# GNN kernel: carried-sum work for the weighted-sum layer moved inside the pooled loop of `first_layers`, with looser gather pacing and reordered tail sides in `gathered_layer`

A Trainium2 kernel in raw Bass, reviewed for correctness before it was run.

## The reference

~~~python
import numpy as np
import jax
import jax.numpy as jnp
def _softmax(x, axis=-1):
    return jax.nn.softmax(x, axis=axis)
def _gelu(x):
    return jax.nn.gelu(x, approximate=True)
def _silu(x):
    return jax.nn.silu(x)
def _sigmoid(x):
    return jax.nn.sigmoid(x)
def _layernorm(x, axis=-1, eps=1e-05):
    m = jnp.mean(x, axis=axis, keepdims=True)
    v = jnp.var(x, axis=axis, keepdims=True)
    return (x - m) / jnp.sqrt(v + eps)
def _scatter_add(tgt, idx, src, axis=0):
    return tgt.at[idx].add(src)
def _segment_sum(src, seg, n):
    return jax.ops.segment_sum(src, seg, n)
kernel_name = 'mk_gnn_preln_d4_gnn_r8_049a5c'
def setup_inputs(seed: int=0):
    np.random.seed(seed)
    _w = jnp.asarray
    def _rec_inputs():
        import jax
        import jax.numpy as jnp
        _gk = jax.random.key(seed)
        x = -0.000202 + 1 * jax.random.normal(jax.random.fold_in(_gk, 1), (12500, 64), jnp.float32)
        _s = jax.random.randint(jax.random.fold_in(_gk, 2), (200000,), 0, 12500, jnp.int32)
        _d = jax.random.randint(jax.random.fold_in(_gk, 3), (200000,), 0, 12500, jnp.int32)
        _loop = jnp.arange(12500, dtype=jnp.int32)
        src = jnp.concatenate([_s, _d, _loop])
        dst = jnp.concatenate([_d, _s, _loop])
        _o = jnp.argsort(dst, stable=True)
        src = src[_o]
        dst = dst[_o]
        edge_attr_32 = -5.16925e-05 + 1.00005 * jax.random.normal(jax.random.fold_in(_gk, 13), (412500, 32), jnp.float32)
        edge_type_8 = jax.random.randint(jax.random.fold_in(_gk, 15), (412500,), 0, 8, jnp.int32)
        edge_weight1 = 0.000109407 + 1.00012 * jax.random.normal(jax.random.fold_in(_gk, 16), (412500, 1), jnp.float32)
        return (x, src, dst, edge_attr_32, edge_type_8, edge_weight1)
    x, src, dst, edge_attr_32, edge_type_8, edge_weight1 = _rec_inputs()
    def _L0_gnn_setup():
        import jax, jax.numpy as jnp
        import numpy as np
        N_NODES = 12500
        N_EDGES = 156250
        D_IN = 64
        D_OUT = 64
        key = jax.random.key(seed)
        k_h, k_e, k_src, k_dst, k_w, k_b = jax.random.split(key, 6)
        h = jax.random.normal(k_h, (N_NODES, D_IN), dtype=jnp.float32)
        e = jax.random.normal(k_e, (N_EDGES, 1), dtype=jnp.float32)
        src = jax.random.randint(k_src, (N_EDGES,), 0, N_NODES, dtype=jnp.int64)
        dst = jax.random.randint(k_dst, (N_EDGES,), 0, N_NODES, dtype=jnp.int64)
        W = jax.random.normal(k_w, (D_OUT, D_IN), dtype=jnp.float32) / np.sqrt(D_IN)
        b = jax.random.normal(k_b, (D_OUT,), dtype=jnp.float32) * 0.01
        return {'h': h, 'e': e, 'src': src, 'dst': dst, 'W': W, 'b': b}
    _L0_gnn_all = _L0_gnn_setup()
    _L0_gnn_in = {k: v for k, v in _L0_gnn_all.items() if k in ('W', 'b')}
    del _L0_gnn_all
    def _L1_gnn_setup():
        import jax, jax.numpy as jnp
        import numpy as np
        N_NODES = 12500
        N_EDGES = 400000
        EDGE_OUT = 32
        HID = 128
        NODE_OUT = 64
        N_GRAPHS = 16
        key = jax.random.key(seed)
        ks = jax.random.split(key, 9)
        x = jax.random.normal(ks[0], (N_NODES, 64), dtype=jnp.float32)
        edge_index = jax.random.randint(ks[1], (2, N_EDGES), 0, N_NODES, dtype=jnp.int64)
        edge_attr = jax.random.normal(ks[2], (N_EDGES, EDGE_OUT), dtype=jnp.float32)
        u = jax.random.normal(ks[3], (N_GRAPHS, 1), dtype=jnp.float32)
        batch = jnp.sort(jax.random.randint(ks[4], (N_NODES,), 0, N_GRAPHS, dtype=jnp.int64))
        d_in = 3 * EDGE_OUT + 1
        W1 = jax.random.normal(ks[5], (d_in, HID), dtype=jnp.float32) / np.sqrt(d_in)
        b1 = jnp.zeros((HID,), dtype=jnp.float32)
        W2 = jax.random.normal(ks[6], (HID, NODE_OUT), dtype=jnp.float32) / np.sqrt(HID)
        b2 = jnp.zeros((NODE_OUT,), dtype=jnp.float32)
        return {'x': x, 'edge_index': edge_index, 'edge_attr': edge_attr, 'u': u, 'batch': batch, 'W1': W1, 'b1': b1, 'W2': W2, 'b2': b2}
    _L1_gnn_all = _L1_gnn_setup()
    _L1_gnn_in = {k: v for k, v in _L1_gnn_all.items() if k in ('u', 'W1', 'b1', 'W2', 'b2')}
    del _L1_gnn_all
    def _L2_gnn_setup():
        import jax, jax.numpy as jnp
        import numpy as np
        N_NODES = 6250
        N_EDGES = 100000
        FEAT_DIM = 64
        NUM_RELS = 8
        key = jax.random.key(seed)
        k1, k2, k3, k4, k5 = jax.random.split(key, 5)
        features = jax.random.normal(k1, (N_NODES, FEAT_DIM), dtype=jnp.float32)
        limit = np.sqrt(2.0) * np.sqrt(6.0 / (FEAT_DIM + FEAT_DIM))
        weight_r = jax.random.uniform(k2, (NUM_RELS, FEAT_DIM, FEAT_DIM), dtype=jnp.float32, minval=-limit, maxval=limit)
        src = jax.random.randint(k3, (N_EDGES,), 0, N_NODES, dtype=jnp.int64 if jax.config.jax_enable_x64 else jnp.int32)
        dst = jax.random.randint(k4, (N_EDGES,), 0, N_NODES, dtype=src.dtype)
        etype = jax.random.randint(k5, (N_EDGES,), 0, NUM_RELS, dtype=src.dtype)
        return {'features': features, 'weight_r': weight_r, 'src': src, 'dst': dst, 'etype': etype}
    _L2_gnn_all = _L2_gnn_setup()
    _L2_gnn_in = {k: v for k, v in _L2_gnn_all.items() if k in ('weight_r',)}
    del _L2_gnn_all
    def _L3_gnn_setup():
        import jax, jax.numpy as jnp
        import numpy as np
        N_NODES = 6250
        N_EDGES = 200000
        D_FEAT = 64
        NEG_SLOPE = 0.2
        key = jax.random.key(seed)
        k1, k2, k3, k4, k5 = jax.random.split(key, 5)
        z = jax.random.normal(k1, (N_NODES, D_FEAT), dtype=jnp.float32)
        attn_l = jax.random.normal(k2, (D_FEAT,), dtype=jnp.float32) * 0.1
        attn_r = jax.random.normal(k3, (D_FEAT,), dtype=jnp.float32) * 0.1
        src = jax.random.randint(k4, (N_EDGES,), 0, N_NODES, dtype=jnp.int32)
        dst = jax.random.randint(k5, (N_EDGES,), 0, N_NODES, dtype=jnp.int32)
        return {'z': z, 'attn_l': attn_l, 'attn_r': attn_r, 'src': src, 'dst': dst}
    _L3_gnn_all = _L3_gnn_setup()
    _L3_gnn_in = {k: v for k, v in _L3_gnn_all.items() if k in ('attn_l', 'attn_r')}
    del _L3_gnn_all
    return {'x': x, 'src': src, 'dst': dst, 'edge_attr_32': edge_attr_32, 'edge_type_8': edge_type_8, 'edge_weight1': edge_weight1, 'L0_gnn_W': _L0_gnn_in['W'], 'L0_gnn_b': _L0_gnn_in['b'], 'L1_gnn_u': _L1_gnn_in['u'], 'L1_gnn_W1': _L1_gnn_in['W1'], 'L1_gnn_b1': _L1_gnn_in['b1'], 'L1_gnn_W2': _L1_gnn_in['W2'], 'L1_gnn_b2': _L1_gnn_in['b2'], 'L2_gnn_weight_r': _L2_gnn_in['weight_r'], 'L3_gnn_attn_l': _L3_gnn_in['attn_l'], 'L3_gnn_attn_r': _L3_gnn_in['attn_r']}
def reference(x, src, dst, edge_attr_32, edge_type_8, edge_weight1, L0_gnn_W, L0_gnn_b, L1_gnn_u, L1_gnn_W1, L1_gnn_b1, L1_gnn_W2, L1_gnn_b2, L2_gnn_weight_r, L3_gnn_attn_l, L3_gnn_attn_r):
    import jax
    import jax.numpy as jnp
    def _L0_gnn_ref(h, e, src, dst, W, b):
        import jax, jax.numpy as jnp
        import numpy as np
        N_NODES = 12500
        N_EDGES = 156250
        D_IN = 64
        D_OUT = 64
        m = h[src] * e
        ft = jax.ops.segment_sum(m, dst, num_segments=N_NODES)
        return ft @ W.T + b
    def _L1_gnn_ref(x, edge_index, edge_attr, u, batch, W1, b1, W2, b2):
        import jax, jax.numpy as jnp
        import numpy as np
        N_NODES = 12500
        N_EDGES = 400000
        EDGE_OUT = 32
        HID = 128
        NODE_OUT = 64
        N_GRAPHS = 16
        N = x.shape[0]
        row = edge_index[0]
        seg_sum = jax.ops.segment_sum(edge_attr, row, num_segments=N)
        seg_max = jax.ops.segment_max(edge_attr, row, num_segments=N)
        cnt = jax.ops.segment_sum(jnp.ones((edge_attr.shape[0], 1), edge_attr.dtype), row, num_segments=N)
        seg_mean = seg_sum / jnp.maximum(cnt, 1.0)
        seg_max = jnp.where(cnt > 0, seg_max, 0.0)
        h = jnp.concatenate([seg_sum, seg_max, seg_mean, u[batch]], axis=1)
        h = jax.nn.relu(h @ W1 + b1)
        return h @ W2 + b2
    def _L2_gnn_ref(features, weight_r, src, dst, etype):
        import jax, jax.numpy as jnp
        import numpy as np
        N_NODES = 6250
        N_EDGES = 100000
        FEAT_DIM = 64
        NUM_RELS = 8
        N, D = features.shape
        c = 0.2
        deg = jax.ops.segment_sum(jnp.ones(dst.shape, dtype=features.dtype), dst, num_segments=N)
        hw = jnp.einsum('nd,rdf->rnf', features, weight_r)
        msg = hw[etype, src] / deg[dst][:, None]
        M = jax.ops.segment_sum(msg, dst, num_segments=N)
        updated = jax.nn.relu(c * features + (1.0 - c) * M)
        return jnp.where((deg > 0)[:, None], updated, features)
    def _L3_gnn_ref(z, attn_l, attn_r, src, dst):
        import jax, jax.numpy as jnp
        import numpy as np
        N_NODES = 6250
        N_EDGES = 200000
        D_FEAT = 64
        NEG_SLOPE = 0.2
        n = z.shape[0]
        el = z @ attn_l
        er = z @ attn_r
        e = jax.nn.leaky_relu(el[src] + er[dst], negative_slope=NEG_SLOPE)
        m = jax.ops.segment_max(e, dst, num_segments=n)
        ex = jnp.exp(e - m[dst])
        den = jax.ops.segment_sum(ex, dst, num_segments=n)
        a = ex / den[dst]
        msg = z[src] * a[:, None]
        rst = jax.ops.segment_sum(msg, dst, num_segments=n)
        return jax.nn.elu(rst)
    edge_index = jnp.stack([src, dst])
    batch0 = jnp.zeros((12500,), jnp.int32)
    h = jnp.maximum(_layernorm(x, axis=-1), 0.0)
    x = x + _L0_gnn_ref(h, edge_weight1, src, dst, L0_gnn_W, L0_gnn_b)
    h = jnp.maximum(_layernorm(x, axis=-1), 0.0)
    x = x + _L1_gnn_ref(h, edge_index, edge_attr_32, L1_gnn_u, batch0, L1_gnn_W1, L1_gnn_b1, L1_gnn_W2, L1_gnn_b2)
    h = jnp.maximum(_layernorm(x, axis=-1), 0.0)
    x = x + _L2_gnn_ref(h, L2_gnn_weight_r, src, dst, edge_type_8)
    h = jnp.maximum(_layernorm(x, axis=-1), 0.0)
    x = x + _L3_gnn_ref(h, L3_gnn_attn_l, L3_gnn_attn_r, src, dst)
    return x
_drawn_inputs = setup_inputs
def setup_inputs(seed=0):
    import zlib
    import numpy as np
    out = dict(_drawn_inputs(seed))
    spreads = {'L1_gnn_b1': (0.0, 0.528), 'L1_gnn_b2': (0.0, 0.305)}
    factors = {'L0_gnn_b': 21.99, 'L1_gnn_u': 5.281, 'L3_gnn_attn_l': 8.0, 'L3_gnn_attn_r': 8.0}
    for name, (base, spread) in spreads.items():
        noise = np.random.default_rng([zlib.crc32(name.encode()), seed]).standard_normal(out[name].shape)
        drawn = base * np.exp(spread * noise) if base else spread * noise
        out[name] = jnp.asarray(drawn.astype(out[name].dtype))
    for name, factor in factors.items():
        out[name] = (out[name] * factor).astype(out[name].dtype)
    return out
~~~

## The kernel before

This version passed the check below.

Parts that the change does not touch are left out, as marked.

~~~python
import concourse.bass as bass
from concourse import mybir
from contextlib import ExitStack
P = 128
D = 64
A = 32
HID = 128
LOW = -1.7e38
F32 = mybir.dt.float32
BF16 = mybir.dt.bfloat16
F8 = mybir.dt.float8e4
I32 = mybir.dt.int32
I16 = mybir.dt.int16
U8 = mybir.dt.uint8
ALU = mybir.AluOpType
ACT = mybir.ActivationFunctionType
AX = mybir.AxisListType.X
class Steps:
    def __init__(self, engine, sem):
        self.engine, self.sem, self.count = engine, sem, 0
    def done(self, instruction):
        self.count += 1
        instruction.then_inc(self.sem, 1)
        self.engine.wait_ge(self.sem, self.count)
def build(nc, x, src, dst, etype, weight, attr, W0, b0, u, W1, b1, W2, b2, Wr, attn_l, attn_r, out, L):
    J = src.shape[1]
    NCH = J // L
    EP = P * J
    N = out.shape[0]
    HT = x.shape[0] // P
    NP = HT * P
    R = Wr.shape[0]
    TG = 7
    NG = HT // TG
    HL = L // 2
    FM = D + 2
    WAYS = 4
    assert NCH % 6 == 0 and HT % TG == 0 and L % WAYS == 0 and NP > N and NP < 2 ** 15 and WAYS * HT <= 512
    h_table = nc.dram_tensor("h_table", [NP, D], F32, kind="Internal").ap()
    rel_table = nc.dram_tensor("rel_table", [R * NP, D], F32, kind="Internal").ap()
    att_table = nc.dram_tensor("att_table", [NP, D + 1], F32, kind="Internal").ap()
    rel_index = nc.dram_tensor("rel_index", [P, J], I32, kind="Internal").ap()
    er_table = nc.dram_tensor("er_table", [NP, 1], F32, kind="Internal").ap()
    er_start = nc.dram_tensor("er_start", [EP + NP, 1], F32, kind="Internal").ap()
    scan_wsum = nc.dram_tensor("scan_wsum", [EP + 1, D], F32, kind="Internal").ap()
    scan_pool = nc.dram_tensor("scan_pool", [EP + 1, D], F32, kind="Internal").ap()
    scan_rel = nc.dram_tensor("scan_rel", [EP + 1, D], F32, kind="Internal").ap()
    scan_att = nc.dram_tensor("scan_att", [EP + 1, FM], F32, kind="Internal").ap()
    by_src = nc.dram_tensor("by_src", [EP + 2, A + 1], F32, kind="Internal").ap()
    key_rows = nc.dram_tensor("key_rows", [NCH, 2 * P, L], I16, kind="Internal").ap()
    low_rows = nc.dram_tensor("low_rows", [NCH, P, L], U8, kind="Internal").ap()
    ctx = ExitStack()
    with ctx:
        def sb(name, shape, dt=F32, c=ctx):
            return c.enter_context(nc.sbuf_tensor(name, shape, dt))
        def ps(name, shape, dt=F32, c=ctx):
            return c.enter_context(nc.psum_tensor(name, shape, dt))
        phase_sems = []
        def semaphore(name, c=None):
            if c is None:
                return ctx.enter_context(nc.semaphore(name))
            phase_sems.append(c.enter_context(nc.semaphore(name)))
# ... lines 63 to 88 left out
        TP = 2 * TG
        NPC = HT // TP
# ... lines 91 to 113 left out
        H = sb("H", [P, HT, D])
        early = ExitStack()
        wt_all = sb("wt_all", [P, J], c=early)
        lead = dict(rows=[sb(f"lead_rows{s}", [P, L, D], c=early) for s in range(2)],
                    gathered=[semaphore(f"lead_gathered{s}") for s in range(2)])
# ... lines 119 to 124 left out
        with ExitStack() as c:
# ... lines 126 to 131 left out
            s_types, s_index = semaphore("types_loaded", c), semaphore("index_ready", c)
            s_x = [semaphore(f"x_loaded{n}", c) for n in range(NPC)]
            s_made, s_filled, s_steps, s_var, s_root, s_h, s_table = (
                semaphore(n, c) for n in
# ... lines 136 to 149 left out
            def _(dve):
                nc.vector.memset(zero_row[:], 0.0).then_inc(s_filled, 1)
                nc.vector.memset(zeros[:], 0.0).then_inc(s_filled, 1)
                nc.vector.memset(sentinel[:, 0:A + 1], -1.0).then_inc(s_filled, 1)
                nc.vector.memset(sentinel[:, A + 1:], -2.0).then_inc(s_filled, 1)
                steps = Steps(dve, s_steps)
                norm = GroupNorm(dve, steps, square, s_var, s_root, X0, H0)
                for g in range(NG + 1):
                    if g < NG:
                        dve.wait_ge(s_x[g // 2], 16)
                        norm.centre(g)
                    if g >= 1:
                        norm.scale(g - 1, tiles(H0, g - 1)).then_inc(s_h, 1)
                nc.vector.memset(src_all[:, J:], 0)
                dve.wait_ge(s_types, 80)
                nc.vector.scalar_tensor_tensor(types[:], src_all[:, 0:J], float(R), types[:], ALU.mult, ALU.add).then_inc(s_index, 1)
                dve.wait_ge(s_made, 5)
                nc.vector.tensor_copy(iota_b[:], iota_i[:])
# ... lines 168 to 180 left out
            def _(sp):
                piece = lambda a, n: a.rearrange("(h p) d -> p h d", p=P)[:, n * TP:(n + 1) * TP, :]
                for n in range(NPC):
                    sp.dma_start(X0[:, n * TP:(n + 1) * TP, :], piece(x, n)).then_inc(s_x[n], 16)
                sp.wait_ge(s_filled, 4)
                for rows in (scan_wsum, scan_pool, scan_rel):
# ... lines 187 to 191 left out
                for n in range(NPC):
                    sp.wait_ge(s_h, 2 * n + 2)
                    sp.dma_start(piece(h_table, n), H0[:, n * TP:(n + 1) * TP, :]).then_inc(s_table, 16)
                sp.wait_ge(s_table, 16 * (7 + NPC + 1))
        def gathered_layer(kind, table, width, rows_out, c0, c1, index, counts=None, pooled=False, weights=None,
                           carried=None):
            F = FM if kind == "att" else D
            NAME = f"{kind}{c0}"
            NC = c1 - c0
            SIDE = J // NC
            HG = SIDE // HL
            NB = HG
            BY, PBY = 512 // L, 512 // SIDE
            with ExitStack() as c:
                def slots(name, shape, dt=F32):
                    return [sb(f"{NAME}_{name}{s}", shape, dt, c) for s in range(2)]
                def sem(name):
                    return semaphore(f"{NAME}_{name}", c)
                G = lead["rows"] if counts else slots("G", [P, L, width])
                S = slots("S", [P, L, F]) if kind == "att" else 2 * [sb(f"{NAME}_S", [P, L, F], F32, c)]
# ... lines 212 to 219 left out
                gathered = lead["gathered"] if pooled else [semaphore(f"{NAME}_gathered{s}") for s in range(2)]
# ... lines 221 to 223 left out
                PRIMED = 3 if kind == "att" else 1
# ... lines 225 to 227 left out
                if counts:
# ... lines 229 to 234 left out
                    SW = WAYS if by == "src" else 1
# ... lines 236 to 243 left out
                    C = ps(f"{NAME}_C", [P, 512], c=c)
# ... lines 245 to 262 left out
                if kind == "att":
# ... lines 264 to 275 left out
                    er_fetched, key_copied, er_loaded = semaphore("er_fetched"), sem("key_copied"), sem("er_loaded")
# ... lines 277 to 280 left out
                def _(sp):
# ... lines 282 to 285 left out
                    if counts and by == "src":
                        by_chunk = lambda a: a.rearrange("p (k j) -> p k j", k=NCH)
                        sp.wait_ge(rows_made, 1)
                        sp.dma_start(key_rows[:, 0:P, :].rearrange("k p j -> p k j"),
                                     none16[:].unsqueeze(1).to_broadcast([P, NCH, L])).then_inc(rows_stored, 16)
                        sp.dma_start(key_rows[:, P:2 * P, :].rearrange("k p j -> p k j"), by_chunk(key16)).then_inc(rows_stored, 16)
                        sp.dma_start(low_rows.rearrange("k p j -> p k j"), by_chunk(low8)).then_inc(rows_stored, 16)
                        sp.wait_ge(rows_stored, 48)
                    if pooled:
                        with sp.Fori(0, NC // 2) as i:
                            for s in range(2):
                                side = (2 * i + s) * SIDE
                                sp.wait_ge(pscanned, 2 * i + s + 1)
                                sp.dma_start(prow[:, 0:SIDE, :], sorted_rows(0)[:, bass.ds(side, SIDE), :]).then_inc(prow_loaded, 16)
                                sp.dma_start(prow[:, SIDE:SIDE + 1, :], sorted_rows(1)[:, bass.ds(side + SIDE - 1, 1), :]).then_inc(prow_loaded, 16)
                @block.gpsimd
                def _(pool):
                    if kind == "att":
                        pool.wait_ge(key_copied, 1)
                        pool.indirect_dma_start(out=er_first[:], out_offset=None, in_=er_table,
                                                in_offset=bass.IndirectOffsetOnAxis(ap=key_first[:, 0:1], axis=0)
                                                ).then_inc(er_fetched, 16)
                    def gather(i, s):
                        pool.wait_ge(index_ready, 2 * i + s + 1)
                        pool.wait_ge(turned, 2 * i + s + 1)
                        if counts:
                            pool.wait_ge(oh_used, 2 * HG * i + (s * HG + 1))
                        pool.sem_inc(issuing, 1)
                        for j in range(L):
                            pool.indirect_dma_start(
                                out=G[s][:, j, :], out_offset=None, in_=table,
                                in_offset=bass.IndirectOffsetOnAxis(ap=idx[s][:, j:j + 1], axis=0)
                            ).then_inc(gathered[s], 16)
                    with pool.Fori(1 if pooled else 0, NC // 2) as i:
                        for s in range(2):
                            gather(i, s)
                    if counts and not pooled:
                        pool.wait_ge(turned, NC + 1)
                        gather_lead(pool, 0, c1)
                    if pooled:
                        pool.wait_ge(pstored, 16 + 32 * NC)
                        pool.wait_ge(pstate_ready, NC + 1)
                        fetch(pool, scan_pool, end_src, H, 1, range(EARLY))
                @block.vector
                def _(dve):
                    v = nc.vector
                    def count_side(i, s):
                        k = 2 * i + s
                        dve.wait_ge(parted, k + 2)
# ... lines 335 to 340 left out
                        for g in range(HG):
                            n, b = 2 * HG * i + s * HG + g, (s * HG + g) % NB
                            dve.wait_ge(oh_used, n + 2)
                            dve.sem_inc(making, 1)
                            part = lambda m, w: parts[:, m, g * HL:(g + 1) * HL].unsqueeze(2).to_broadcast([P, HL, w])
                            iota = lambda w: iota_b[:, 0:w].unsqueeze(1).to_broadcast([P, HL, w])
                            v.tensor_tensor(low[b][:], iota(P), part(0, P), ALU.is_equal, saturate=False)
                            v.tensor_tensor(high[b][:], iota(HT), part(1, HT), ALU.is_equal, saturate=False).then_inc(oh_ready, 1)
                    def pool_side(i, s):
                        k = 2 * i + s
                        dve.wait_ge(prow_loaded, 32 * k + 32)
                        dve.wait_ge(pscanned, k + 1)
                        v.tensor_tensor(pfirst[:, 0:1], prow[:, 1:2, A], prow[:, 0:1, A], ALU.is_equal)
                        v.tensor_tensor(psame[:, :, 1:SIDE], prow[:, 2:SIDE + 1, A].unsqueeze(1).to_broadcast([P, PBY, SIDE - 1]),
                                        prow[:, 1:SIDE, A].unsqueeze(1).to_broadcast([P, PBY, SIDE - 1]), ALU.is_equal).then_inc(psame_ready, 1)
                        dve.wait_ge(psame_ready, k + 1)
                        v.tensor_scalar(pfirst[:, 1:2], pfirst[:, 0:1], -LOW, LOW, ALU.mult, ALU.add)
# ... lines 358 to 362 left out
                        for top_f in range(2):
                            if top_f:
                                dve.wait_ge(psummed, k + 1)
                            v.scalar_tensor_tensor(pGf[:, :, 0], pstate[:, top_f * A:(top_f + 1) * A], pfirst[:, top_f:top_f + 1],
                                                   prow[:, 1, 0:A], ALU.add if top_f else ALU.mult,
                                                   ALU.max if top_f else ALU.add).then_inc(pbegun, 1)
                            dve.wait_ge(pbegun, 2 * k + top_f + 1)
                            for f in range(0, A, PBY):
                                n = min(PBY, A - f)
                                flat = lambda a: a.rearrange("p f j -> p (f j)")
                                last = v.tensor_tensor_scan(
                                    flat(pSf[:, top_f * A + f:top_f * A + f + n, :]), flat((pcut if top_f else psame)[:, 0:n, :]),
                                    flat(pGf[:, f:f + n, :]), 0.0,
                                    ALU.add if top_f else ALU.mult, ALU.max if top_f else ALU.add)
                            last.then_inc(pscanned if top_f else psummed, 1)
                        dve.wait_ge(pscanned, k + 2)
                        v.tensor_copy(pstate[:], pSf[:, :, SIDE - 1]).then_inc(pstate_ready, 1)
# ... lines 380 to 416 left out
                    def own(i, s):
# ... lines 418 to 433 left out
                            if kind == "wsum":
                                v.tensor_copy(wt_near[s], weights[:, bass.ds(at, L)]).then_inc(wt_near_ready, 1)
                                dve.wait_ge(wt_near_ready, k + 1)
                                v.tensor_tensor(Gf[:], by_feature, wt_near[s].unsqueeze(1).to_broadcast([P, D, L]), ALU.mult).then_inc(turned, 1)
                            dve.wait_ge(scanned, k + PRIMED)
                            if kind == "att":
# ... lines 440 to 456 left out
                                dve.wait_ge(ex_near_ready, k + 1)
                                v.tensor_copy(wide[:, :, 1:L], ex[s][:, 0, 1:L].unsqueeze(1).to_broadcast([P, BY, L - 1])).then_inc(wide_ready, 1)
                                v.tensor_tensor(Gf[:], by_feature, ex_near[s][:, 1, :].unsqueeze(1).to_broadcast([P, D, L]), ALU.mult).then_inc(turned, 1)
                                v.tensor_tensor_scan(S[s][:, :, D], ex_near[s][:, 0, :], ex[s][:, 1, :], S[1 - s][:, L - 1, D:D + 1], ALU.mult, ALU.add)
                            dve.wait_ge(turned, k + 3)
# ... lines 462 to 470 left out
                            last.then_inc(scanned, 1)
                    def side(i, s):
                        if counts:
                            count_side(i, s)
                        if pooled:
                            pool_side(i, s)
                    with dve.Fori(0, NC // 2 - 1) as i:
                        for s in range(2):
                            own(i, s)
                            side(i, s)
                    own(NC // 2 - 1, 0)
                    side(NC // 2 - 1, 0)
                    side(NC // 2 - 1, 1)
                    own(NC // 2 - 1, 1)
                    if counts:
                        steps = Steps(dve, place_steps)
                        dve.wait_ge(counted, 1)
                        if by == "src":
                            v.tensor_reduce(count[:], C[:, 0:SW * HT].rearrange("p (w h) -> p h w", w=SW), AX, ALU.add).then_inc(count_ready, 1)
                            v.tensor_copy(streams[:], C[:, 0:SW * HT].rearrange("p (w h) -> p w h", w=SW))
                        else:
                            v.tensor_copy(count[:], C[:, 0:HT]).then_inc(count_ready, 1)
# ... lines 493 to 505 left out
                    if c1 < NCH:
                        dve.wait_ge(scanned, NC + PRIMED)
                        v.tensor_copy(carried[:], Sf[:, :, L - 1])
                @block.scalar
                def _(act):
# ... lines 511 to 571 left out
                    for s in range(2):
                        act.wait_ge(stored[s], 16 + 16 * (NC // 2))
                    if pooled:
                        act.wait_ge(pstored, 16 + 32 * NC)
                if counts:
                    @block.tensor
                    def _(pe):
# ... lines 579 to 583 left out
                        with pe.Fori(0, NC // 2) as i:
                            for g in range(2 * HG):
                                pe.wait_ge(oh_ready, 2 * HG * i + g + 1)
                                pe.sem_inc(counting, 1)
                                for j in range(HL):
                                    w = (g * HL + j) % SW
                                    last = mm(C[:, w * HT:(w + 1) * HT], low[g % NB][:, j, :], high[g % NB][:, j, :],
                                              start=False, stop=False, skip_group_check=True)
                                last.then_inc(oh_used, 1)
                        mm(C[:, 0:SW * HT], zero_b[:, 0:P], zero_b[:, 0:SW * HT], start=False, stop=True, skip_group_check=True).then_inc(counted, 1)
                        pe.wait_ge(count_ready, 1)
                        mm(within[:, 0:HT], below_b[:], count[:], start=True, stop=True)
                        mm(total[:, 0:HT], ones[:], count[:], start=True, stop=True).then_inc(prefix_ready, 1)
        def scatter_by_source(lead_chunk):
            STEPS = L // WAYS
            W = WAYS * HT
            with ExitStack() as c:
                def slots(name, shape, dt=F32, n=2):
                    return [sb(f"sort_{name}{s}", shape, dt, c) for s in range(n)]
                def sem(name):
                    return semaphore(f"sort_{name}", c)
                free = H[:].rearrange("p h d -> p (h d)")
                RW = L * (A + 1)
# ... lines 607 to 627 left out
                scattered = [semaphore(f"scattered{s}") for s in range(2)]
# ... lines 629 to 633 left out
                PIECES = 4
                PIECE = L // PIECES
# ... lines 636 to 638 left out
                def _(sp):
                    with sp.Fori(0, NCH // 2) as i:
                        for s in range(2):
                            k = 2 * i + s
                            sp.wait_ge(ranked, k + 1)
                            sp.dma_start(keys[:].unsqueeze(1), earlier_keys[:, bass.ds(k, 1), :]).then_inc(keys_loaded, 16)
                            sp.dma_start(lows[:].unsqueeze(1), every_low[:, bass.ds(k, 1), :]).then_inc(keys_loaded, 16)
                            sp.wait_ge(rows_ready, k + 1)
# ... lines 647 to 785 left out
        fetched = [[semaphore(f"fetched{way}_{n}") for n in range(NPC)] for way in range(2)]
        EARLY = 2 * TP
        def fetch(pool, rows, end, V, way, tiles_of=range(HT)):
            for h in tiles_of:
                pool.indirect_dma_start(out=V[:, h, :], out_offset=None, in_=rows,
                                        in_offset=bass.IndirectOffsetOnAxis(ap=end[:, h:h + 1], axis=0)).then_inc(fetched[way][h // TP], 16)
        def await_group(engine, g, way, nth):
            engine.wait_ge(fetched[way][g * TG // TP], 16 * TP * nth)
        def await_fetch(engine, way, nth):
            for piece in fetched[way]:
                engine.wait_ge(piece, 16 * TP * nth)
        class Carry:
            def __init__(self, kind, rows, F, c, pR):
# ... lines 799 to 808 left out
                self.s_keys, self.s_tail, self.s_flags, self.s_T, self.s_cinT, self.s_cinP, self.s_cin, self.s_e, self.s_exp = (
                    semaphore(f"{kind}_c_{n}", c) for n in
                    ("keys", "tail", "flags", "turned", "cinT", "cin_turned", "cin", "expo", "exped"))
            def load(self, sp):
# ... lines 813 to 818 left out
                sp.dma_start(self.tail[:], self.rows[0:EP, :].rearrange("(p j) f -> p j f", p=P)[:, J - 1, :]).then_inc(self.s_tail, 16)
            def vector(self, dve, st):
                v, F, kind, pR = nc.vector, self.F, self.kind, self.pR
                ek, fl, fk, d0, d1, cinT, mc, tmp, cin, contT, tmT = (
# ... lines 823 to 887 left out
            def scalar(self, act):
                act.wait_ge(self.s_e, 2)
                nc.scalar.activation(self.tmp[:], self.tmp[:], ACT.Exp)
                nc.scalar.activation(self.d1[:, 1:P], self.d1[:, 1:P], ACT.Exp).then_inc(self.s_exp, 1)
            def tensor(self, pe):
                mm, F, pR, fl, tail = nc.tensor.matmul, self.F, self.pR, self.fl, self.tail
                pe.wait_ge(self.s_tail, 16)
# ... lines 895 to 898 left out
                mm(pR[1][0:F, P:2 * P], fl[:, 1:2].to_broadcast([P, F]), ident[:], start=True, stop=True)
                mm(pR[1][0:F, 0:P], fl[:, 0:1].to_broadcast([P, F]), ident[:], start=True, stop=True).then_inc(self.s_T, 1)
                pe.wait_ge(self.s_cinT, 1)
                if self.kind == "att":
                    mm(pR[1][:, 0:F], self.mc[:], ident[0:F, 0:F], start=True, stop=True)
                mm(pR[0][:, 0:F], self.cinT[:], ident[0:F, 0:F], start=True, stop=True).then_inc(self.s_cinP, 1)
                pe.wait_ge(self.s_cin, 1)
            def select(self, g, sel, iota_g):
                return nc.vector.tensor_scalar(sel[g % 2][:], iota_g[:], self.fk[:, g:g + 1], None, ALU.is_equal)
            def hand(self, g, sel, pK):
                for t in range(TG):
                    last = nc.tensor.matmul(pK[:, t * (self.F + 1):(t + 1) * (self.F + 1)], sel[g % 2][:, t * P:(t + 1) * P],
# ... lines 911 to 914 left out
        def first_layers():
            with ExitStack() as c:
                V, VP = sb("V_wsum", [P, HT, D], c=c), H
# ... lines 918 to 929 left out
                VT = sb("VT", [P, TG * P], c=c)
# ... lines 931 to 933 left out
                NT = len(pair_starts) * P
# ... lines 935 to 939 left out
                pO = ps("pO1", [P, 512], c=c)
                pW = [ps(f"pW1_{s}", [P, 512], c=c) for s in range(2)]
                (s_w, s_iota, s_wt, s_wT, s_steps, s_sel, s_K, s_rows, s_turned, s_VT, s_hidP, s_hid, s_out, s_added,
                 s_var, s_root, s_h, s_hturned, s_HT, s_prod, s_made) = (
                    semaphore(f"fl_{n}", c) for n in
                    ("weights", "iota", "w_turned", "wT", "steps", "sel", "K", "rows", "turned", "VT", "hidP", "hid", "out",
                     "added", "var", "root", "h", "h_turned", "HT", "prod", "made"))
                s_stored = [semaphore(f"fl_stored{s}", c) for s in range(2)]
                pR = [pH[:, 0:512], pH[:, 512:1024]]
                wsum, pooled = Carry("wsum", scan_wsum, D, c, pR), Carry("pool", scan_pool, D, c, pR)
                block = phase(c)
                NW = 16 * (10 + NPC)
                out_view = pO[:, 0:TG * D].rearrange("p (t d) -> p t d", t=TG)
                @block.sync
                def _(sp):
                    pooled.load(sp)
                    wsum.load(sp)
                    for half in range(2):
                        sp.dma_start(w0[:, half * D:(half + 1) * D], W0).then_inc(s_w, 16)
                        sp.dma_start(wr[half * D:(half + 1) * D, half], Wr.rearrange("r d f -> d r f")).then_inc(s_w, 16)
                    for tile, a in ((w1, W1), (w2, W2), (bias0, b0.unsqueeze(0).to_broadcast([P, D])),
                                    (bias2, b2.unsqueeze(0).to_broadcast([P, D]))):
                        sp.dma_start(tile[:], a).then_inc(s_w, 16)
                    sp.dma_start(b_hid[:], b1.unsqueeze(1), allow_slow_non_contiguous=True).then_inc(s_w, 16)
                    sp.dma_start(u_b[:], u[0:1, 0:1].to_broadcast([P, 1]), allow_slow_non_contiguous=True).then_inc(s_w, 16)
                    for n in range(NPC):
                        sp.dma_start(X[:, n * TP:(n + 1) * TP, :],
                                     x.rearrange("(h p) d -> p h d", p=P)[:, n * TP:(n + 1) * TP, :]).then_inc(s_w, 16)
                    for g in range(NG):
                        sp.wait_ge(s_made, TG * (g + 1))
                        sp.dma_start(rel_table.rearrange("(h p r) d -> p h (r d)", p=P, r=R)[:, g * TG:(g + 1) * TG, :],
                                     made[g % 2][:]).then_inc(s_stored[g % 2], 16)
                    for s in range(2):
                        sp.wait_ge(s_stored[s], 16 * (NG // 2))
                @block.gpsimd
                def _(pool):
                    nc.gpsimd.iota(iota_g[:], [[1, TG * P]], base=0, channel_multiplier=0,
                                   allow_small_or_imprecise_dtypes=True).then_inc(s_iota, 1)
                    fetch(pool, scan_pool, end_src, VP, 1, range(EARLY, HT))
                    fetch(pool, scan_wsum, end_dst, V, 0)
                    await_fetch(pool, 1, 1)
                    await_fetch(pool, 0, 1)
                @block.vector
                def _(dve):
                    v = nc.vector
                    st = Steps(dve, s_steps)
                    for half in range(2):
                        v.memset(w0T[half * D:(half + 1) * D, 1 - half, :], 0.0)
                        v.memset(wr[half * D:(half + 1) * D, 1 - half], 0.0)
                    pooled.vector(dve, st)
                    wsum.vector(dve, st)
                    dve.wait_ge(s_w, NW)
                    dve.wait_ge(s_wt, 1)
                    v.tensor_copy(w0T[0:D, 0, :], pO[0:D, 0:D])
                    v.tensor_copy(w0T[D:P, 1, :], pO[D:P, 0:D]).then_inc(s_wT, 1)
                    dve.wait_ge(s_iota, 1)
                    for g in range(2):
                        pooled.select(g, sel, iota_g).then_inc(s_sel, 1)
                    st.done(v.tensor_tensor(bias0[:], bias0[:], bias2[:], ALU.add))
                    st.done(v.tensor_tensor(X[:], X[:], bias0[:].unsqueeze(1).to_broadcast([P, HT, D]), ALU.add))
                    st.done(v.tensor_scalar(rcount[:], count_src[:], 1.0, None, ALU.max))
                    st.done(v.reciprocal(rcount[:], rcount[:]))
                    for s in range(2):
                        v.tensor_copy(V3[s][:, :, 3 * A:3 * A + 1], u_b[:].unsqueeze(1).to_broadcast([P, TG, 1]))
                    def add_out(n):
                        dve.wait_ge(s_out, n + 1)
                        xg = tiles(X, n % NG)
                        v.tensor_tensor(xg, xg, out_view, ALU.add).then_inc(s_added, 1)
                        dve.wait_ge(s_added, n + 1)
                    for g in range(NG):
# ... lines 1010 to 1012 left out
                        if g >= 2:
                            dve.wait_ge(s_turned, g - 1)
                        v.tensor_tensor(v3[:, :, 0:A], tiles(VP, g)[:, :, 0:A], K3[:, :, 0:A], ALU.add)
                        st.done(v.tensor_scalar(absent[:], K3[:, :, D], -LOW, LOW, ALU.mult, ALU.add))
                        v.tensor_tensor(v3[:, :, 2 * A:3 * A], v3[:, :, 0:A], group_wide(rcount, g, A), ALU.mult)
                        st.done(v.tensor_tensor(carried_max[:], K3[:, :, A:D], absent[:].unsqueeze(2).to_broadcast([P, TG, A]), ALU.add))
                        v.tensor_tensor(v3[:, :, A:2 * A], tiles(VP, g)[:, :, A:D], carried_max[:], ALU.max).then_inc(s_rows, 1)
                        n = g + 2
                        (pooled if n < NG else wsum).select(n % NG, sel, iota_g).then_inc(s_sel, 1)
                        if g >= 1:
                            add_out(g - 1)
                    add_out(NG - 1)
                    norm = GroupNorm(dve, st, square, s_var, s_root, X, H)
                    for n in range(NG + 2):
                        if n >= 2:
                            norm.scale(n - 2, tiles(H, n - 2)).then_inc(s_h, 1)
                        if n < NG:
                            await_group(dve, n, 0, 1)
                            dve.wait_ge(s_K, NG + n + 1)
                            v.tensor_tensor(tiles(V, n), tiles(V, n), wsum.view(pK)[:, :, 0:D], ALU.add).then_inc(s_rows, 1)
                            if n + 2 < NG:
                                wsum.select(n + 2, sel, iota_g).then_inc(s_sel, 1)
                        if 1 <= n <= NG:
                            add_out(NG + n - 1)
                            norm.centre(n - 1)
                @block.scalar
                def _(act):
# ... lines 1040 to 1047 left out
                    for n in range(1, NG + 2):
# ... lines 1049 to 1055 left out
                        if n >= 2:
                            for t in range(TG):
# ... lines 1058 to 1060 left out
                                act.wait_ge(s_prod, k + 1)
                                a.copy(made[n % 2][:, t, :], pW[k % 2][:]).then_inc(s_made, 1)
                                if t == 4 and n <= NG:
                                    group_root(act, n - 1, s_var, s_root)
                        else:
                            group_root(act, n - 1, s_var, s_root)
                @block.tensor
                def _(pe):
                    mm = nc.tensor.matmul
                    pooled.tensor(pe)
                    wsum.tensor(pe)
                    pe.wait_ge(s_w, NW)
                    nc.tensor.transpose(pO[:, 0:D], w0[:], ident[0:D, 0:D]).then_inc(s_wt, 1)
                    pe.wait_ge(s_wT, 1)
                    def hand(n):
                        pe.wait_ge(s_sel, n + 1)
                        (pooled if n < NG else wsum).hand(n % NG, sel, pK).then_inc(s_K, 1)
                    def turn(rows, F):
                        for t in range(TG):
                            last = nc.tensor.transpose(pV[0:F, t * P:(t + 1) * P], rows[:, t, 0:F], ident[:])
# ... lines 1081 to 1107 left out
                            turn(V3[g % 2], 3 * A + 1).then_inc(s_turned, 1)
                            hand(g + 1)
                        if g >= 1:
                            pe.wait_ge(s_hid, g)
                            project(g - 1)
                        if g < NG:
                            pe.wait_ge(s_VT, g + 1)
                            mm(pH[:, 0:512], w1[:], VT[0:3 * A + 1, 0:512], start=True, stop=True)
                            mm(pH[:, 512:TG * P], w1[:], VT[0:3 * A + 1, 512:TG * P], start=True, stop=True).then_inc(s_hidP, 1)
                    for n in range(1, NG + 2):
                        if n >= 2:
                            pe.wait_ge(s_h, n - 1)
                            turn_pairs(tiles(H, n - 2)).then_inc(s_hturned, 1)
                        if n <= NG:
                            pe.wait_ge(s_rows, NG + n)
                            if n < NG:
                                hand(NG + n)
                            if n >= 2:
                                pe.wait_ge(s_HT, n - 1)
# ... lines 1127 to 1135 left out
        def relation_update():
            with ExitStack() as c:
                V = sb("V_rel", [P, HT, D], c=c)
# ... lines 1139 to 1148 left out
                s_w, s_node, s_steps, s_sel, s_K, s_rows, s_var, s_root, s_table, s_er, s_stored = (
                    semaphore(f"ru_{n}", c) for n in
                    ("weights", "node", "steps", "sel", "K", "rows", "var", "root", "table", "er", "stored"))
                s_spread = semaphore("er_spread")
# ... lines 1153 to 1155 left out
                def _(sp):
                    carry.load(sp)
                    sp.dma_start(al[:], attn_l.unsqueeze(0).to_broadcast([P, D])).then_inc(s_w, 16)
                    sp.dma_start(ar[:], attn_r.unsqueeze(0).to_broadcast([P, D])).then_inc(s_w, 16)
                    for n in range(NPC):
                        sp.wait_ge(s_table, 2 * n + 2)
                        sp.dma_start(att_table.rearrange("(h p) d -> p h d", p=P)[:, n * TP:(n + 1) * TP, :],
                                     zt[:, n * TP:(n + 1) * TP, :]).then_inc(s_stored, 16)
                    sp.dma_start(er_table.rearrange("(h p) o -> p (h o)", p=P), er[:], allow_slow_non_contiguous=True).then_inc(s_stored, 16)
                    sp.wait_ge(s_stored, 16 * NPC + 16)
                @block.gpsimd
                def _(pool):
# ... lines 1168 to 1180 left out
                def _(dve):
# ... lines 1182 to 1186 left out
                    for g in range(2):
                        carry.select(g, sel, iota_g).then_inc(s_sel, 1)
                    none = stat[:, 3, :]
                    st.done(v.tensor_scalar(none, count_dst[:], 0.0, None, ALU.is_equal))
# ... lines 1191 to 1198 left out
                    st.done(v.tensor_scalar(by_degree[:], by_degree[:], 0.8, None, ALU.mult))
                    dve.wait_ge(s_w, 32)
                    norm = GroupNorm(dve, st, square, s_var, s_root, X, H)
                    for g in range(NG + 1):
                        if g < NG:
# ... lines 1204 to 1207 left out
                            if g + 2 < NG:
                                carry.select(g + 2, sel, iota_g).then_inc(s_sel, 1)
                            dve.wait_ge(s_rows, g + 1)
                            v.tensor_tensor(part[:], tiles(H, g), group_wide(keep_h, g, D), ALU.mult)
# ... lines 1212 to 1229 left out
                def _(pe):
                    carry.tensor(pe)
                    for g in range(NG):
                        pe.wait_ge(s_sel, g + 1)
                        if g >= 2:
                            pe.wait_ge(s_rows, g - 1)
                        carry.hand(g, sel, pK[g % 2]).then_inc(s_K, 1)
        def attention_update():
            with ExitStack() as c:
                V = sb("V_att", [P, HT, FM], c=c)
                ea = [sb(f"ea{s}", [P, 2, TG], c=c) for s in range(2)]
                neg = [sb(f"neg{s}", [P, TG, D], c=c) for s in range(2)]
                KW = sb("carried_weighed", [P, TG, D + 1], c=c)
# ... lines 1243 to 1246 left out
                s_iota, s_steps, s_sel, s_K, s_taken, s_e, s_exp, s_m, s_em, s_x, s_out = (
                    semaphore(f"au_{n}", c) for n in
# ... lines 1249 to 1253 left out
                def _(pool):
                    nc.gpsimd.iota(iota_g[:], [[1, TG * P]], base=0, channel_multiplier=0,
                                   allow_small_or_imprecise_dtypes=True).then_inc(s_iota, 1)
                    fetch(pool, scan_att, end_dst, V, 1)
                    await_fetch(pool, 1, 2)
                @block.vector
                def _(dve):
# ... lines 1261 to 1263 left out
                    carry.vector(dve, st)
                    dve.wait_ge(s_iota, 1)
                    for g in range(2):
                        carry.select(g, sel, iota_g).then_inc(s_sel, 1)
                    for n in range(NG + 2):
                        if n < NG:
# ... lines 1270 to 1338 left out
        X = sb("X", [P, HT, D])
# ... lines 1340 to 1345 left out
def kernel(x, src, dst, edge_attr_32, edge_type_8, edge_weight1, L0_gnn_W, L0_gnn_b, L1_gnn_u, L1_gnn_W1, L1_gnn_b1,
# ... lines 1347 to 1350 left out
    L = 60
# ... lines 1352 to 1356 left out
    ins = {k: nc.dram_tensor(f"in_{k}", v.shape, mybir.dt.from_np(v.dtype), kind="ExternalInput").ap() for k, v in arrays.items()}
    out = nc.dram_tensor("out", [n, D], F32, kind="ExternalOutput").ap()
# ... lines 1359 to 1361 left out
def layout(np, L, x, src, dst, attr, etype, weight):
    n, e = x.shape[0], src.shape[0]
    rows = -(-(n + 1) // (14 * P)) * 14 * P
    J = 6 * L * -(-e // (6 * L * P))
# ... lines 1366 to 1378 left out
~~~

## The change

The change shortens the start of `first_layers`. Only the pooled carry runs before the pooled groups. The weighted-sum carry moves to the middle of the group loop and gets its own PSUM banks (`pW`), so it does not disturb `pH`. The loads of `X` get their own semaphore, so the weights can be used before `X` arrives. In `gathered_layer`, the pooled gathers may run one side further ahead of the counting, and in the last trip the pooled scan goes before the counting, so the early fetch of `scan_pool` starts sooner.

~~~diff
--- before.py
+++ after.py
@@ -308,9 +308,9 @@
                     def gather(i, s):
                         pool.wait_ge(index_ready, 2 * i + s + 1)
                         pool.wait_ge(turned, 2 * i + s + 1)
                         if counts:
-                            pool.wait_ge(oh_used, 2 * HG * i + (s * HG + 1))
+                            pool.wait_ge(oh_used, 2 * HG * i + (s * HG + 1 - (HG if pooled else 0)))
                         pool.sem_inc(issuing, 1)
                         for j in range(L):
                             pool.indirect_dma_start(
                                 out=G[s][:, j, :], out_offset=None, in_=table,
@@ -478,10 +478,13 @@
                         for s in range(2):
                             own(i, s)
                             side(i, s)
                     own(NC // 2 - 1, 0)
-                    side(NC // 2 - 1, 0)
-                    side(NC // 2 - 1, 1)
+                    for s in range(2):
+                        if pooled:
+                            pool_side(NC // 2 - 1, s)
+                        if counts:
+                            count_side(NC // 2 - 1, s)
                     own(NC // 2 - 1, 1)
                     if counts:
                         steps = Steps(dve, place_steps)
                         dve.wait_ge(counted, 1)
@@ -945,11 +948,13 @@
                     ("weights", "iota", "w_turned", "wT", "steps", "sel", "K", "rows", "turned", "VT", "hidP", "hid", "out",
                      "added", "var", "root", "h", "h_turned", "HT", "prod", "made"))
                 s_stored = [semaphore(f"fl_stored{s}", c) for s in range(2)]
                 pR = [pH[:, 0:512], pH[:, 512:1024]]
-                wsum, pooled = Carry("wsum", scan_wsum, D, c, pR), Carry("pool", scan_pool, D, c, pR)
+                wsum, pooled = Carry("wsum", scan_wsum, D, c, pW), Carry("pool", scan_pool, D, c, pR)
+                s_x = semaphore("fl_x", c)
                 block = phase(c)
-                NW = 16 * (10 + NPC)
+                NW = 16 * 10
+                MIDWAY = NG // 2
                 out_view = pO[:, 0:TG * D].rearrange("p (t d) -> p t d", t=TG)
                 @block.sync
                 def _(sp):
                     pooled.load(sp)
@@ -963,9 +968,9 @@
                     sp.dma_start(b_hid[:], b1.unsqueeze(1), allow_slow_non_contiguous=True).then_inc(s_w, 16)
                     sp.dma_start(u_b[:], u[0:1, 0:1].to_broadcast([P, 1]), allow_slow_non_contiguous=True).then_inc(s_w, 16)
                     for n in range(NPC):
                         sp.dma_start(X[:, n * TP:(n + 1) * TP, :],
-                                     x.rearrange("(h p) d -> p h d", p=P)[:, n * TP:(n + 1) * TP, :]).then_inc(s_w, 16)
+                                     x.rearrange("(h p) d -> p h d", p=P)[:, n * TP:(n + 1) * TP, :]).then_inc(s_x, 16)
                     for g in range(NG):
                         sp.wait_ge(s_made, TG * (g + 1))
                         sp.dma_start(rel_table.rearrange("(h p r) d -> p h (r d)", p=P, r=R)[:, g * TG:(g + 1) * TG, :],
                                      made[g % 2][:]).then_inc(s_stored[g % 2], 16)
@@ -986,18 +991,16 @@
                     for half in range(2):
                         v.memset(w0T[half * D:(half + 1) * D, 1 - half, :], 0.0)
                         v.memset(wr[half * D:(half + 1) * D, 1 - half], 0.0)
                     pooled.vector(dve, st)
-                    wsum.vector(dve, st)
+                    dve.wait_ge(s_iota, 1)
+                    for g in range(2):
+                        pooled.select(g, sel, iota_g).then_inc(s_sel, 1)
                     dve.wait_ge(s_w, NW)
                     dve.wait_ge(s_wt, 1)
                     v.tensor_copy(w0T[0:D, 0, :], pO[0:D, 0:D])
                     v.tensor_copy(w0T[D:P, 1, :], pO[D:P, 0:D]).then_inc(s_wT, 1)
-                    dve.wait_ge(s_iota, 1)
-                    for g in range(2):
-                        pooled.select(g, sel, iota_g).then_inc(s_sel, 1)
                     st.done(v.tensor_tensor(bias0[:], bias0[:], bias2[:], ALU.add))
-                    st.done(v.tensor_tensor(X[:], X[:], bias0[:].unsqueeze(1).to_broadcast([P, HT, D]), ALU.add))
                     st.done(v.tensor_scalar(rcount[:], count_src[:], 1.0, None, ALU.max))
                     st.done(v.reciprocal(rcount[:], rcount[:]))
                     for s in range(2):
                         v.tensor_copy(V3[s][:, :, 3 * A:3 * A + 1], u_b[:].unsqueeze(1).to_broadcast([P, TG, 1]))
@@ -1018,10 +1021,15 @@
                         st.done(v.tensor_tensor(carried_max[:], K3[:, :, A:D], absent[:].unsqueeze(2).to_broadcast([P, TG, A]), ALU.add))
                         v.tensor_tensor(v3[:, :, A:2 * A], tiles(VP, g)[:, :, A:D], carried_max[:], ALU.max).then_inc(s_rows, 1)
                         n = g + 2
                         (pooled if n < NG else wsum).select(n % NG, sel, iota_g).then_inc(s_sel, 1)
+                        if g == 0:
+                            dve.wait_ge(s_x, 16 * NPC)
+                            st.done(v.tensor_tensor(X[:], X[:], bias0[:].unsqueeze(1).to_broadcast([P, HT, D]), ALU.add))
                         if g >= 1:
                             add_out(g - 1)
+                        if g == MIDWAY:
+                            wsum.vector(dve, st)
                     add_out(NG - 1)
                     norm = GroupNorm(dve, st, square, s_var, s_root, X, H)
                     for n in range(NG + 2):
                         if n >= 2:
@@ -1067,9 +1075,8 @@
                 @block.tensor
                 def _(pe):
                     mm = nc.tensor.matmul
                     pooled.tensor(pe)
-                    wsum.tensor(pe)
                     pe.wait_ge(s_w, NW)
                     nc.tensor.transpose(pO[:, 0:D], w0[:], ident[0:D, 0:D]).then_inc(s_wt, 1)
                     pe.wait_ge(s_wT, 1)
                     def hand(n):
@@ -1113,8 +1120,10 @@
                         if g < NG:
                             pe.wait_ge(s_VT, g + 1)
                             mm(pH[:, 0:512], w1[:], VT[0:3 * A + 1, 0:512], start=True, stop=True)
                             mm(pH[:, 512:TG * P], w1[:], VT[0:3 * A + 1, 512:TG * P], start=True, stop=True).then_inc(s_hidP, 1)
+                        if g == MIDWAY + 1:
+                            wsum.tensor(pe)
                     for n in range(1, NG + 2):
                         if n >= 2:
                             pe.wait_ge(s_h, n - 1)
                             turn_pairs(tiles(H, n - 2)).then_inc(s_hturned, 1)
~~~

## The check

The check is the build for the chip, then a run in the instruction-level simulator with its race detector on. The run must end, and the outputs must be finite and agree with the reference within bounds. The ways it can end:

A. it passes
B. a data race: two accesses to the same memory (SBUF, PSUM or DRAM) that nothing orders, a PSUM bank conflict among them
C. a semaphore race: a wait that different increments can meet, or an increment or clear that is not ordered with a wait and can change what the wait sees
D. deadlock or hang: instructions wait on each other for ever, whether the build finds the cycle, the simulator stops, or the run times out
E. NaN or inf turns up in an output or on the way
F. wrong values: finite, but they differ from the reference by more than the check allows
G. a read of memory that was never written or still holds another tile's data, or an access out of bounds
H. the build refuses the kernel: no space, an operand or instruction that the hardware rules do not allow, or a check of the builder such as low-precision accumulation
I. the chip stops the program with an error

## The review, before the run

Sizes: HT = 98, TG = 7, NG = 14, NPC = 7, so `MIDWAY` = 7. L = 60, J = 3240, NCH = 54.

**Position of the weighted-sum carry (least trusted).** `Carry.vector` and `Carry.tensor` form a handshake. The PE raises `s_T`, waits for `s_cinT`, raises `s_cinP`, then waits for `s_cin`. The body of `vector` is left out. However, only the PE raises `s_T` and `s_cinP`, and the carried rows come out of `pR` after those matmuls. So `vector` cannot return until the PE has reached `tensor`.

- DVE, trip g of the pooled loop: it writes `V3[g % 2]` and raises `s_rows` to g + 1. It raises `s_sel` to g + 3, then runs `add_out(g - 1)`, which waits for `s_out` ≥ g. After all that at g = 7 it enters `wsum.vector(dve, st)`, with `s_rows` = 8.
- PE, trip g: it runs `turn(V3[g % 2], 3 * A + 1)` and `hand(g + 1)`, then `project(g - 1)`, then the two `pH` matmuls after `s_VT` ≥ g + 1. Only then does it test `if g == MIDWAY + 1`, that is, at the end of trip 8.
- The wait at the head of the PE trip is in a left-out line, but it must be `s_rows` ≥ g + 1. `turn` reads the rows that DVE writes in trip g, `hand(g + 1)` overwrites the `pK` that trip g reads, and the later loop continues the count with `pe.wait_ge(s_rows, NG + n)`.

Trace:
- PE trip 7 passes with `s_rows` = 8, and `project(6)` raises `s_out` to 7.
- DVE's `add_out(6)` then passes, and DVE enters `wsum.vector` and waits for the carry's `s_T`.
- PE finishes trip 7, enters trip 8 and waits for `s_rows` ≥ 9.
- The ninth increment belongs to DVE trip 8, behind the `wsum.vector` that is waiting. The matmul that raises `s_T` is at the end of PE trip 8, behind this wait.

Neither engine can move. ACT then has no ninth `s_turned` to serve, and SP waits for `s_made`. Pool's fetches finish but raise nothing that breaks the cycle. With `if g == MIDWAY` on the PE the two calls would meet, because PE trip 7 needs only eight rows.

The Trainium skill's "Debugging Trainium Hangs" page names an unsatisfiable set of semaphore waits as a usual cause of a kernel-level hang.

**PSUM of the moved carry.** `pW` is first used by the relation products at n ≥ 2 of the second loop, long after. `pH` stays with the hidden layer. The bank choice is sound. `pW[s]` is a tensor rather than an AP, but the visible uses subscript it.

**`s_x` and `NW`.** Ten weight loads remain on `s_w`: two trips of two, four, then two, and 16 * 10 matches. `s_x` gets seven loads and the wait is `16 * NPC`, the full total. The bias add to `X` at g = 0 is completed through `st.done` before `add_out(0)` at g = 1.

**Selection order.** `pooled.select` for 0 and 1 now runs right after `pooled.vector`, which makes `fk`, and after `s_iota`. The `s_sel` count is unchanged. The first `wsum.select` comes at g = 12, after the carry.

**Gather pacing.** The pooled loop starts at i = 1, so the smallest new threshold is 2·HG + 1 − HG = HG + 1, which is positive. Reuse of `G[s]` is still ordered by `turned`, and `idx[s]` by `index_ready`. The `oh_used` wait orders no buffer that the visible gather touches.

**Tail order.** In the visible lines `pool_side` for the last two sides waits for `prow_loaded`, `pscanned` and its own steps, and no visible wait needs the counting first. The early fetch into `H` may now overlap the last `count_side`. That is safe if `low`, `high` and `parts` do not lie in `H`; their allocation is left out, so a small chance of a race remains.

**Numerics.** The sums and their operands are unchanged, so nothing new arises.

Chances: A 6%, B 4%, C 1%, D 85%, E 0.5%, F 1%, G 1%, H 1%, I 0.5%.

Forecast: D

## The result

The version deadlocked.

~~~text
DeadlockException: Deadlock detected!
simulate(): machine quiescent with 64 timeline(s) still parked — deadlock:
  core 0 I-5284: parked on SemWait { wait: SyncWait { sync_type: semaphore, id: 233, ant_name: Some("fl_made"), wait_mode: sem_ge_imm, wait_value: Some(7), wait_reg: None }, receive_overhead_ns: 0 }
  core 0 I-6055: parked on SemWait { wait: SyncWait { sync_type: semaphore, id: 239, ant_name: Some("wsum_c_turned"), wait_mode: sem_ge_imm, wait_value: Some(1), wait_reg: None }, receive_overhead_ns: 7 }
  core 0 I-6056: parked on DeviceAcquire { device: Engine { engine: DVE, component: WAIT_STAGE }, role: OTHER, parts: DeviceParts { mask: 65535, mode: 0 } }
  core 0 I-6057: parked on DeviceAcquire { device: Engine { engine: DVE, component: WAIT_STAGE }, role: OTHER, parts: DeviceParts { mask: 65535, mode: 0 } }
  core 0 I-6059: parked on DeviceAcquire { device: Engine { engine: DVE, component: WAIT_STAGE }, role: OTHER, parts: DeviceParts { mask: 65535, mode: 0 } }
  core 0 I-6060: parked on DeviceAcquire { device: Engine { engine: DVE, component: WAIT_STAGE }, role: OTHER, parts: DeviceParts { mask: 65535, mode: 0 } }
  core 0 I-6061: parked on DeviceAcquire { device: Engine { engine: DVE, component: WAIT_STAGE }, role: OTHER, parts: DeviceParts { mask: 65535, mode: 0 } }
  core 0 I-6063: parked on DeviceAcquire { device: Engine { engine: DVE, component: WAIT_STAGE }, role: OTHER, parts: DeviceParts { mask: 65535, mode: 0 } }
  core 0 I-6065: parked on DeviceAcquire { device: Engine { engine: DVE, component: WAIT_STAGE }, role: OTHER, parts: DeviceParts { mask: 65535, mode: 0 } }
  core 0 I-6067: parked on DeviceAcquire { device: Engine { engine: DVE, component: WAIT_STAGE }, role: OTHER, parts: DeviceParts { mask: 65535, mode: 0 } }
  core 0 I-6469: parked on SemWait { wait: SyncWait { sync_type: semaphore, id: 221, ant_name: Some("fl_turned"), wait_mode: sem_ge_imm, wait_value: Some(9), wait_reg: None }, receive_overhead_ns: 8 }
  core 0 I-6471: parked on DeviceAcquire { device: Engine { engine: Activation, component: WAIT_STAGE }, role: OTHER, parts: DeviceParts { mask: 65535, mode: 0 } }
  core 0 I-6473: parked on DeviceAcquire { device: Engine { engine: Activation, component: WAIT_STAGE }, role: OTHER, parts: DeviceParts { mask: 65535, mode: 0 } }
  core 0 I-6475: parked on DeviceAcquire { device: Engine { engine: Activation, component: WAIT_STAGE }, role: OTHER, parts: DeviceParts { mask: 65535, mode: 0 } }
[cut]
~~~

## The repair

A later version passed the same check. Against the failing version:

~~~diff
--- before.py
+++ after.py
@@ -1115,19 +1115,19 @@
                             turn(V3[g % 2], 3 * A + 1).then_inc(s_turned, 1)
                             hand(g + 1)
                         if g >= 1:
                             pe.wait_ge(s_hid, g)
                             project(g - 1)
                         if g < NG:
                             pe.wait_ge(s_VT, g + 1)
                             mm(pH[:, 0:512], w1[:], VT[0:3 * A + 1, 0:512], start=True, stop=True)
                             mm(pH[:, 512:TG * P], w1[:], VT[0:3 * A + 1, 512:TG * P], start=True, stop=True).then_inc(s_hidP, 1)
-                        if g == MIDWAY + 1:
+                        if g == MIDWAY:
                             wsum.tensor(pe)
                     for n in range(1, NG + 2):
                         if n >= 2:
                             pe.wait_ge(s_h, n - 1)
                             turn_pairs(tiles(H, n - 2)).then_inc(s_hturned, 1)
                         if n <= NG:
                             pe.wait_ge(s_rows, NG + n)
                             if n < NG:
                                 hand(NG + n)
~~~

## Why

**The fault.** The carried-sum exchange for the weighted sum was placed one trip later on TensorE than on VectorE. VectorE calls it under `if g == MIDWAY:` with `wsum.vector(dve, st)`. TensorE called it under `if g == MIDWAY + 1:` with `wsum.tensor(pe)`. Here HT = 98 and `TG = 7`, so NG = 14 and `MIDWAY` = 7.

**Code order on VectorE.** In trip 7 the max into `v3[:, :, A:2 * A]` raises `s_rows` to 8. Then come the select and `add_out(g - 1)`, and last `wsum.vector`. The ninth `s_rows` increment belongs to trip 8, after that call.

**Code order on TensorE.** Trip 8 begins by needing the ninth set of rows, because `turn(V3[g % 2], 3 * A + 1)` reads what VectorE writes in its own trip 8. The call to `wsum.tensor` comes at the end of trip 8, after the turn, the projection and the two `pH` matmuls.

**Who waits for whom.** VectorE, in `wsum.vector`, waits for the carry's `s_T`, which only `wsum.tensor` raises. TensorE has not reached that call, because it waits at the head of trip 8 for rows that VectorE will write only after `wsum.vector` returns. The cycle has two members.

**The message.** The printed names map straight onto this.

- `wsum_c_turned`, wait value 1, is `s_T` of the weighted-sum carry. The eight instructions listed next are parked on acquiring VectorE's wait stage.
- `fl_turned`, wait value 9, is `s_turned`. TensorE raises it once per pooled trip, so the ninth increment is trip 8's turn. The instructions listed after this wait are ScalarE's, so ScalarE has run out of turned rows.
- `fl_made`, wait value 7, is SP's `sp.wait_ge(s_made, TG * (g + 1))` at g = 0. Its increments come from ScalarE's copies of the later relation products, so this is a consequence.

VectorE had also passed `add_out(6)`, which needs the seventh `s_out`. That agrees with TensorE having finished `project(6)` in its trip 7.

**The repair.** The only changed line is `if g == MIDWAY:` on TensorE. TensorE now enters `wsum.tensor` at the end of trip 7. The rows and selections it needs up to that point come from VectorE work that precedes `wsum.vector`: eight `s_rows`, and the nine `s_sel` that `hand(8)` asks for, the ninth raised in VectorE's trip 6. Both engines reach the exchange without needing anything that lies behind it on the other. The cycle itself is gone, so this is a cure. The check was not merely silenced.

**Lines not involved.** The gather threshold `- (HG if pooled else 0)`, the reordered last sides, `s_x` with `NW = 16 * 10`, the earlier selections and the move of the carry to `pW` all stand in the version that passed. By the code, `pW` suits the new place: `pH` then holds the hidden layer that TensorE has just written in that trip. Its reader is in left-out lines, presumably ScalarE's.

**Not settled.** The printed list is cut before any TensorE entry, and the lines at the head of its trip are left out. That its parked wait is on `s_rows` is inferred from the data flow, from the later `pe.wait_ge(s_rows, NG + n)`, and from the missing ninth `fl_turned`. Moving the VectorE call to `MIDWAY + 1` instead should also line the two up (not run).

## On a chip

A chip would hang as well, since the two engines' semaphore waits form a cycle in the code that no timing can open. The Trainium skill's "Debugging Trainium Hangs" page lists an unsatisfiable set of semaphore waits as a cause of kernel hangs and describes how an execute that outlives its timeout ends in `NRT_TIMEOUT` or in status 1204; no chip run is shown.

## The review in hindsight

The review named the cause and the right letter. The deciding step was to write both engines' trips in code order and count: "PE finishes trip 7, enters trip 8 and waits for `s_rows` ≥ 9", against a ninth increment that lies behind `wsum.vector` on VectorE.

It did not need the left-out body of `Carry.vector`. It reasoned from who raises `s_T` and `s_cinP` that the call cannot return before TensorE reaches `tensor`.

Its side predictions, a missing ninth `s_turned` for ScalarE and SP held on `s_made`, both appear in the tool's list. The cure it suggested, `if g == MIDWAY` on TensorE, is the repair that passed.

The head wait of the TensorE trip was inferred and said to be so. The printed list is cut before it could confirm that wait directly.

## What to carry to other kernels

When a two-way exchange between engines is moved into a loop that already passes data between them, write each engine's trip in order and find the last increment each side needs before it enters the exchange. Every such increment that the other side raises, itself or through a third engine that waits on it, must come before that side blocks in the exchange. Loops that look skewed by a trip, such as one that handles `g - 1`, do not by themselves justify skewing the exchange by a trip. Count every wait on the way into the exchange, the one at the loop head included.
